# A change to a kernel

A Trainium2 kernel in Tile for eight cores. Each change is traced through the code before it is run; then its result is given, and at the end why.

## The inputs

From the reference program:

~~~python
kernel_name = 'mk_prb_d1_jaxref_r4_0970cb'
_drawn_inputs = setup_float32
def setup_float32(seed: int=0):
    np.random.seed(seed)
    _w = jnp.asarray
    def _L0_attn_setup():
        import jax, jax.numpy as jnp
        import numpy as np
        B, L, D = (2, 512, 256)
        H, HD = (16, 64)
        LD = 64
        key = jax.random.key(0)
        ks = jax.random.split(key, 6)
        s = lambda fan_in: 1.0 / np.sqrt(fan_in)
        x_bld = jax.random.normal(ks[0], (B, L, D), dtype=jnp.float32)
        Wq = jax.random.normal(ks[1], (D, H, HD), dtype=jnp.float32) * s(D)
        Wkv_down = jax.random.normal(ks[2], (D, LD), dtype=jnp.float32) * s(D)
        Wk_up = jax.random.normal(ks[3], (LD, H, HD), dtype=jnp.float32) * s(LD)
        Wv_up = jax.random.normal(ks[4], (LD, H, HD), dtype=jnp.float32) * s(LD)
        Wout = jax.random.normal(ks[5], (H, HD, D), dtype=jnp.float32) * s(H * HD)
        return {'x_bld': x_bld, 'Wq': Wq, 'Wkv_down': Wkv_down, 'Wk_up': Wk_up, 'Wv_up': Wv_up, 'Wout': Wout}
    _L0_attn_in = _L0_attn_setup()
    def _L0_ffn_setup():
        import jax, jax.numpy as jnp
        import numpy as np
        D_MODEL = 256
        key = jax.random.key(0)
        k_x, k_w, k_a1, k_a2 = jax.random.split(key, 4)
        x = jax.random.normal(k_x, (4, 512, D_MODEL), dtype=jnp.float32)
        weight = jax.random.normal(k_w, (D_MODEL, D_MODEL), dtype=jnp.float32) * 0.02
        aux_weight1 = jax.random.normal(k_a1, (D_MODEL, D_MODEL), dtype=jnp.float32) * 0.02
        aux_weight2 = jax.random.normal(k_a2, (D_MODEL, D_MODEL), dtype=jnp.float32) * 0.02
        bias = jnp.zeros((D_MODEL,), dtype=jnp.float32)
        return {'x': x, 'weight': weight, 'aux_weight1': aux_weight1, 'aux_weight2': aux_weight2, 'bias': bias}
    _L0_ffn_in = _L0_ffn_setup()
    _d = {'L0_attn_x_bld': _L0_attn_in['x_bld'], 'L0_attn_Wq': _L0_attn_in['Wq'], 'L0_attn_Wkv_down': _L0_attn_in['Wkv_down'], 'L0_attn_Wk_up': _L0_attn_in['Wk_up'], 'L0_attn_Wv_up': _L0_attn_in['Wv_up'], 'L0_attn_Wout': _L0_attn_in['Wout'], 'L0_ffn_weight': _L0_ffn_in['weight'], 'L0_ffn_aux_weight1': _L0_ffn_in['aux_weight1'], 'L0_ffn_aux_weight2': _L0_ffn_in['aux_weight2'], 'L0_ffn_bias': _L0_ffn_in['bias']}
    _x0 = _d['L0_attn_x_bld']
    _d['L0_attn_x_bld'] = jax.random.normal(jax.random.fold_in(jax.random.key(0), 1), (8, 1024, 256), dtype=_x0.dtype)
    del _x0
    return _d
def setup_float32(seed=0):
    import zlib
    import numpy as np
    out = dict(_drawn_inputs(seed))
    spreads = {'L0_ffn_bias': (0.0, 0.1)}
    factors = {}
    for name, (base, spread) in spreads.items():
        noise = np.random.default_rng([zlib.crc32(name.encode()), seed]).standard_normal(out[name].shape)
        drawn = base * np.exp(spread * noise) if base else spread * noise
        out[name] = jnp.asarray(drawn.astype(out[name].dtype))
    for name, factor in factors.items():
        out[name] = (out[name] * factor).astype(out[name].dtype)
    return out
def setup_inputs():
    return {k: jnp.asarray(v).astype(jnp.bfloat16) for k, v in setup_float32(0).items()}
~~~

## The kernel

This version passes the check below.

~~~python
import concourse.tile as tile
from concourse import bass, mybir
from concourse.libnrt import PhysicalAddress
from concourse.replica_groups import get_dma_mask_from_physical, logical_to_physical_core_id
BF = mybir.dt.bfloat16
F32 = mybir.dt.float32
ACT = mybir.ActivationFunctionType
ALU = mybir.AluOpType
ET = mybir.EngineType
NC = 4
ORDER = (3, 2, 1, 0)
LAST = ORDER[-1]
def input_shard_spec():
    return {"L0_attn_x_bld": (("core_a", "core_b", "hbm"), None, None)}
def kernel(tc, ins, outs):
    nc = tc.nc
    x = ins["L0_attn_x_bld"]
    out = outs[0]
    with (
        tc.sbuf_pool(name="const", bufs=1) as cp,
        tc.sbuf_pool(name="work", bufs=2) as wp,
        tc.sbuf_pool(name="pp", bufs=8) as pp,
        tc.psum_pool(name="ps", bufs=1) as sps,
        tc.psum_pool(name="po", bufs=1) as ops,
        tc.psum_pool(name="pm", bufs=1) as mps,
    ):
        msgs = [[2 * c, 2 * c + 1] for c in ORDER[:-1]] + [[2 * LAST], [2 * LAST + 1]]
        recv = [cp.tile([128, 8, len(m), 256], BF, name=f"recv{i}") for i, m in enumerate(msgs)]
        with tc.collective(replica_groups=[list(range(8))], shared_outs=[r[:] for r in recv], sems=NC + 1) as cc:
            with tc.manual_schedule(engines={ET.PE, ET.Activation, ET.DVE, ET.Pool}):
                body(tc, nc, cc, ins, x, out, recv, cp, wp, pp, sps, ops, mps)
def body(tc, nc, cc, ins, x, out, recv, cp, wp, pp, sps, ops, mps):
    warm = cp.tile([128, 512], BF, name="warm")
    nc.vector.memset(warm[:], 0.0)
    x_sb = cp.tile([128, 8, 256], BF, name="x_sb")
    xr = x[0].rearrange("(t p) d -> p t d", p=128)
    kw_sb = cp.tile([64, 1024], BF, name="kw_sb")
    wv_sb = cp.tile([64, 1024], BF, name="wv_sb")
    wq_sb = cp.tile([128, 2, 1024], BF, name="wq_sb")
    wqr = ins["L0_attn_Wq"].rearrange("(c p) h k -> p c (h k)", p=128)
    wd_sb = cp.tile([128, 2, 2, 64], BF, name="wd_sb")
    wdr = ins["L0_attn_Wkv_down"].rearrange("(c p) l -> p c l", p=128)
    wo_sb = cp.tile([128, 8, 256], BF, name="wo_sb")
    w1_sb = cp.tile([128, 2, 256], BF, name="w1_sb")
    w2_sb = cp.tile([128, 2, 256], BF, name="w2_sb")
    w3_sb = cp.tile([128, 2, 256], BF, name="w3_sb")
    bias_sb = cp.tile([128, 256], BF, name="bias_sb")
    ident = cp.tile([128, 128], BF, name="ident")
    def ld_x(i, eng):
        eng.dma_start(out=x_sb[:, 2 * i:2 * i + 2, :], in_=xr[:, 2 * i:2 * i + 2, :])
    ld_x(3, nc.sync)
    nc.scalar.dma_start(out=kw_sb[:], in_=ins["L0_attn_Wk_up"].rearrange("c h k -> c (h k)"))
    ld_x(0, nc.sync)
    nc.scalar.dma_start(out=wq_sb[:, :, 0:512], in_=wqr[:, :, 0:512])
    ld_x(1, nc.sync)
    nc.scalar.dma_start(out=wd_sb[:, :, 0, :], in_=wdr)
    ld_x(2, nc.sync)
    nc.sync.dma_start(out=wq_sb[:, :, 512:1024], in_=wqr[:, :, 512:1024])
    nc.sync.dma_start(out=wv_sb[:], in_=ins["L0_attn_Wv_up"].rearrange("c h k -> c (h k)"))
    nc.sync.dma_start(out=wo_sb[:], in_=ins["L0_attn_Wout"].rearrange("(j s) k o -> (s k) j o", s=2))
    nc.sync.dma_start(out=w1_sb[:], in_=ins["L0_ffn_weight"].rearrange("(c p) o -> p c o", p=128))
    nc.sync.dma_start(out=w2_sb[:], in_=ins["L0_ffn_aux_weight1"].rearrange("(c p) o -> p c o", p=128))
    nc.sync.dma_start(out=w3_sb[:], in_=ins["L0_ffn_aux_weight2"].rearrange("(c p) o -> p c o", p=128))
    nc.sync.dma_start(out=bias_sb[:], in_=ins["L0_ffn_bias"][None, :].to_broadcast([128, 256]))
    nhalf = cp.tile([128, 2], F32, name="nhalf")
    nc.gpsimd.memset(nhalf[:], -0.5)
    nc.gpsimd.memset(ident[:], 1.0)
    nc.gpsimd.affine_select(out=ident[:], in_=ident[:], pattern=[[-1, 128]], compare_op=ALU.is_equal,
                            fill=0.0, base=0, channel_multiplier=1)
    wkbd = cp.tile([128, 8, 128], BF, name="wkbd")
    wvbd = cp.tile([128, 8, 128], BF, name="wvbd")
    nc.vector.memset(wkbd[:], 0.0)
    nc.vector.memset(wvbd[:], 0.0)
    lat_aug = cp.tile([128, 8, 65], BF, name="lat_aug")
    nc.vector.memset(lat_aug[:, :, 64:65], 1.0)
    flip = [0]
    def stage(shape, dt):
        flip[0] += 1
        n = ("m", "s0", "o", "s1", "s2")[flip[0] % 5]
        return {"m": mps, "o": ops}.get(n, sps).tile(shape, dt, name=n)
    def stage2(shape, dt):
        flip[0] += 1
        return (mps, sps)[flip[0] % 2].tile(shape, dt, name=("m", "s2")[flip[0] % 2])
    def stage_m(shape, dt):
        return ops.tile(shape, dt, name="o")
    def misc(shape, dt):
        return mps.tile(shape, dt, name="m")
    st = cp.tile([128, 8, 6], F32, name="st")
    mv = cp.tile([128, 8, 2], F32, name="mv")
    rstd = cp.tile([128, 8, 1], F32, name="rstd")
    xn = cp.tile([128, 8, 256], BF, name="xn")
    xnT = cp.tile([128, 2, 1024], BF, name="xnT")
    def ln_stats(i):
        for t in (2 * i, 2 * i + 1):
            nc.vector.bn_stats(out=st[:, t, :], in_=x_sb[:, t, :])
            nc.vector.bn_aggr(out=mv[:, t, :], in_=st[:, t, :])
        t2 = slice(2 * i, 2 * i + 2)
        nc.gpsimd.tensor_scalar_add(rstd[:, t2, :], mv[:, t2, 1:2], 1e-5)
        nc.gpsimd.tensor_tensor(out=rstd[:, t2, :], in0=rstd[:, t2, :], in1=nhalf[:, :, None], op=ALU.pow)
    def ln_norm(i, eng):
        for t in (2 * i, 2 * i + 1):
            eng.tensor_scalar(out=xn[:, t, :], in0=x_sb[:, t, :], scalar1=mv[:, t, 0:1],
                              scalar2=rstd[:, t, :], op0=ALU.subtract, op1=ALU.mult)
    def evac(eng, out_, in_):
        if eng == "A":
            nc.scalar.copy(out=out_, in_=in_)
        else:
            nc.vector.tensor_copy(out=out_, in_=in_)
    def xn_t(i, alloc, eng):
        pt = alloc([128, 2, 2, 128], BF)
        for c in range(2):
            for k in range(2):
                nc.tensor.transpose(pt[:, c, k, :], xn[:, 2 * i + k, c * 128:(c + 1) * 128], ident[:])
        evac(eng, xnT[:, :, i * 256:(i + 1) * 256], pt[:].rearrange("p c k q -> p c (k q)"))
    wqT = cp.tile([128, 8, 2, 128], BF, name="wqT")
    wqk = cp.tile([128, 2, 8, 128], BF, name="wqk")
    wvo = cp.tile([128, 8, 256], BF, name="wvo")
    w12T = cp.tile([128, 2, 256], BF, name="w12T")
    w1T = cp.tile([128, 2, 256], BF, name="w1T")
    wf = cp.tile([128, 2, 256], BF, name="wf")
    xf = cp.tile([128, 8, 256], F32, name="xf")
    def kv_t(dst, src, alloc, engs):
        pt = alloc([128, 8, 64], BF)
        for j in range(8):
            nc.tensor.transpose(pt[:, j, :], src[:, j * 128:(j + 1) * 128], ident[0:64, 0:64])
        for a in range(2):
            for s in range(2):
                h = slice(s * 64, s * 64 + 64)
                evac(engs[a], dst[h, 4 * a:4 * a + 4, h], pt[h, 4 * a:4 * a + 4, :])
    def wq_t(jj, alloc, eng):
        pt = alloc([128, 2, 2, 128], BF)
        for k in range(2):
            for c in range(2):
                nc.tensor.transpose(pt[:, k, c, :], wq_sb[:, c, (2 * jj + k) * 128:(2 * jj + k + 1) * 128], ident[:])
        evac(eng, wqT[:, 2 * jj:2 * jj + 2].rearrange("p a b c -> p (a b c)"), pt[:].rearrange("p a b c -> p (a b c)"))
    def wqk_mm(half, c, alloc, eng):
        pw = alloc([128, 4, 128], F32)
        for i in range(4):
            j = 4 * half + i
            nc.tensor.matmul(pw[:, i, :], lhsT=wqT[:, j, c, :], rhs=wkbd[:, j, :], start=True, stop=True)
        evac(eng, wqk[:, c, 4 * half:4 * half + 4, :], pw[:])
    latT = cp.tile([128, 1024], BF, name="latT")
    def lat(i, alloc, engs):
        pl = alloc([128, 384], F32)
        q = slice(i * 256, i * 256 + 256)
        for c in range(2):
            nc.tensor.matmul(pl[:, 0:256], lhsT=wd_sb[:, c, :, :].rearrange("p a l -> p (a l)"),
                             rhs=xnT[:, c, q], start=(c == 0), stop=(c == 1))
        for k in range(2):
            t = 2 * i + k
            for c in range(2):
                nc.tensor.matmul(pl[:, 256 + 64 * k:320 + 64 * k], lhsT=xnT[:, c, t * 128:(t + 1) * 128],
                                 rhs=wd_sb[:, c, 0, :], start=(c == 0), stop=(c == 1))
        evac(engs[0], latT[:, q], pl[:, 0:256])
        evac(engs[1], lat_aug[:, 2 * i:2 * i + 2, 0:64], pl[:, 256:384].rearrange("p (a b) -> p a b", a=2))
    def wvo_mm(i, eng="D"):
        pw = misc([128, 2, 256], F32)
        for k in range(2):
            nc.tensor.matmul(pw[:, k, :], lhsT=wvbd[:, 2 * i + k, :], rhs=wo_sb[:, 2 * i + k, :], start=True, stop=True)
        evac(eng, wvo[:, 2 * i:2 * i + 2], pw[:])
    def w1_t():
        pt = misc([128, 2, 2, 128], BF)
        for c in range(2):
            for k in range(2):
                nc.tensor.transpose(pt[:, k, c, :], w1_sb[:, c, k * 128:(k + 1) * 128], ident[:])
        nc.vector.tensor_copy(out=w1T[:].rearrange("p a b -> p (a b)"), in_=pt[:].rearrange("p a b c -> p (a b c)"))
    def wf_mm(dst, lh, rh):
        pw = misc([128, 2, 256], F32)
        for m in range(2):
            for c in range(2):
                nc.tensor.matmul(pw[:, m, :], lhsT=lh[:, c, m * 128:(m + 1) * 128], rhs=rh[:, c, :],
                                 start=(c == 0), stop=(c == 1))
        nc.vector.tensor_copy(out=dst[:], in_=pw[:])
    hbs = {}
    def ffn_a(i):
        pf = misc([128, 2, 256], F32)
        for k in range(2):
            for c in range(2):
                t = 2 * i + k
                nc.tensor.matmul(pf[:, k, :], lhsT=xnT[:, c, t * 128:(t + 1) * 128], rhs=wf[:, c, :],
                                 start=(c == 0), stop=(c == 1))
        hbs[i] = wp.tile([128, 2, 256], F32, name="hb")
        nc.vector.tensor_add(hbs[i][:], pf[:], bias_sb[:, None, :].to_broadcast([128, 2, 256]))
    def ffn_b(i):
        nc.scalar.activation(out=hbs[i][:], in_=hbs[i][:], func=ACT.Tanh)
        nc.gpsimd.tensor_add(xf[:, 2 * i:2 * i + 2, :], hbs[i][:], x_sb[:, 2 * i:2 * i + 2, :])
    qT = cp.tile([128, NC, 8, 256], BF, name="qT")
    def qproj2(c, j, eng="D", alloc=misc):
        pq = alloc([128, 2, 256], F32)
        for i in range(2):
            for k in range(2):
                nc.tensor.matmul(pq[:, i, :], lhsT=wqk[:, k, j + i, :], rhs=xnT[:, k, c * 256:(c + 1) * 256],
                                 start=(k == 0), stop=(k == 1))
        evac(eng, qT[:, c, j:j + 2, :], pq[:])
    def qproj(c, j, pq):
        for k in range(2):
            nc.tensor.matmul(pq, lhsT=wqk[:, k, j, :], rhs=xnT[:, k, c * 256:(c + 1) * 256],
                             start=(k == 0), stop=(k == 1))
        return lambda: nc.vector.tensor_copy(out=qT[:, c, j, :], in_=pq)
    rall = cp.tile([128, NC, 8, 2, 2], F32, name="rall")
    outt = cp.tile([128, NC, 2, 256], BF, name="outt")
    ons = {c: cp.tile([128, 2, 8, 128], BF, name=f"on{c}") for c in range(NC)}
    oTs = {c: cp.tile([128, 8, 256], BF, name=f"oT{c}") for c in range(NC)}
    def y_half(c, qb):
        py = misc([128, 256], F32)
        for j in range(8):
            nc.tensor.matmul(py[:], lhsT=oTs[c][:, j, qb * 128:(qb + 1) * 128], rhs=wvo[:, j, :],
                             start=(j == 0), stop=(j == 7))
        nc.vector.tensor_add(outt[:, c, qb], py[:], xf[:, 2 * c + qb, :])
    def send(ci, c, tt):
        lo, hi = tt[0] - 2 * c, tt[-1] - 2 * c + 1
        for arm in tc.SwitchCoreId([ET.Pool, ET.SP], n=128):
            me = arm.logical % 8
            base = arm.logical - me
            dst = logical_to_physical_core_id(base, arm.node_id_4)
            dpa = PhysicalAddress.from_phys(dst, node_id=arm.node_id_4)
            if me == 0:
                orr = out.rearrange("b (t p) d -> p b t d", p=128)
                nc.sync.dma_start(out=orr[:, 0, tt[0]:tt[-1] + 1, :], in_=outt[:, c, lo:hi])
            else:
                mask = get_dma_mask_from_physical(arm.pa.phys, dst)
                cc.remote_dma(recv[ci][:, me], outt[:, c, lo:hi], remote_sem=cc.sems[ci],
                              pid=dpa.pnc, routing_id=dpa.rid, dma_engine_mask=mask)
    def receive(ci, tt, engs):
        for arm in tc.SwitchCoreId([ET.Pool, ET.SP, ET.Activation], n=128):
            me = arm.logical % 8
            base = arm.logical - me
            dst = logical_to_physical_core_id(base, arm.node_id_4)
            if me == 0:
                cc.wait_entry_barrier(synchronizes=[recv[ci][:]])
                inc = 0
                for r in range(1, 8):
                    p = logical_to_physical_core_id(base + r, arm.node_id_4)
                    inc += bin(get_dma_mask_from_physical(p, dst)).count("1")
                cc.wait_inc(cc.sems[ci], inc, acquire=[recv[ci][:]])
                orr = out.rearrange("b (t p) d -> p b t d", p=128)
                for i, t in enumerate(tt):
                    engs[i].dma_start(out=orr[:, 1:8, t, :], in_=recv[ci][:, 1:8, i, :])
    sflip = [0]
    def s_part(c, j, g):
        sflip[0] += 1
        n = sflip[0] % (2 if c == LAST else 3)
        sp = sps.tile([128, 2, 512], F32, name=f"s{n}")
        pt = pp.tile([128, 2, 512], BF, name="pt")
        if g < c:
            blocks = [(2 * g, 0, 0), (2 * g + 1, 256, 0)]
            w = 512
        else:
            blocks = [(2 * c, 0, 0), (2 * c + 1, 256, 128)]
            w = 384
        for kb, col, q0 in blocks:
            for s in range(2):
                h = slice(s * 64, s * 64 + 64)
                nc.tensor.matmul(sp[:, s, col:col + 256 - q0], lhsT=latT[h, kb * 128:(kb + 1) * 128],
                                 rhs=qT[h, c, j, q0:256], start=True, stop=True)
        nc.scalar.activation(out=pt[:, :, 0:w], in_=sp[:, :, 0:w], func=ACT.Exp, scale=0.125)
        if g == c:
            v = pt[:].rearrange("p s (b q) -> p s b q", b=2)[:, :, :, 0:128]
            nc.gpsimd.affine_select(out=v, in_=v, pattern=[[0, 2], [0, 2], [1, 128]], compare_op=ALU.is_ge,
                                    fill=0.0, base=0, channel_multiplier=-1)
        return pt, blocks
    pos = {}
    seen = {}
    def pv_part(c, j, pt, blocks):
        first = (c, j) not in pos
        if first:
            pos[c, j] = ops.tile([128, 2, 2, 65], F32, name="o")
            seen[c, j] = 0
        po = pos[c, j]
        for kb, col, q0 in blocks:
            for qb in range(q0 // 128, 2):
                for s in range(2):
                    o = col + qb * 128 - q0
                    nc.tensor.matmul(po[:, qb, s, :], lhsT=pt[:, s, o:o + 128], rhs=lat_aug[:, kb, :],
                                     start=first, stop=True, skip_group_check=True)
                    first = False
        seen[c, j] += 1
        if seen[c, j] == c + 1:
            nc.vector.reciprocal(out=rall[:, c, j], in_=po[:, :, :, 64])
            nc.vector.tensor_mul(ons[c][:, :, j, :].rearrange("p b (s k) -> p b s k", s=2), po[:, :, :, 0:64],
                                 rall[:, c, j][:, :, :, None].to_broadcast([128, 2, 2, 64]))
            return True
        return False
    def tr(items, extra=()):
        pt = misc([128, 2, 2, 256], BF)
        for i, (c, j) in enumerate(items):
            for qb in range(2):
                nc.tensor.transpose(pt[:, 0, i, qb * 128:(qb + 1) * 128], ons[c][:, qb, j, :], ident[:])
        ev = [f(pt[:, 1].bitcast(F32).rearrange("p a b -> p (a b)")) for f in extra]
        for i, (c, j) in enumerate(items):
            nc.vector.tensor_copy(out=oTs[c][:, j, :], in_=pt[:, 0, i, :])
        for e in ev:
            e()
    ws = sps.tile([128, 2, 512], F32, name="s2")
    for _ in range(6):
        nc.tensor.matmul(ws[:, 0, :], lhsT=warm[:, 0:128], rhs=warm[:], start=True, stop=True)
    def dummy(n):
        pd = mps.tile([128, 256], F32, name="m")
        for _ in range(n):
            nc.tensor.matmul(pd[:], lhsT=warm[:, 0:128], rhs=warm[:, 0:256], start=True, stop=True)
    ln_stats(3)
    kv_t(wkbd, kw_sb, stage, "AA")
    wq_t(0, stage, "A")
    wq_t(1, stage, "A")
    ln_stats(0)
    nc.gpsimd.tensor_copy(out=wd_sb[:, :, 1, :], in_=wd_sb[:, :, 0, :])
    ln_norm(3, nc.vector)
    xn_t(3, stage, "A")
    ln_stats(1)
    wqk_mm(0, 0, stage, "A")
    wqk_mm(0, 1, stage, "A")
    ln_norm(0, nc.vector)
    xn_t(0, stage, "A")
    ln_stats(2)
    lat(3, stage, "DD")
    qproj2(3, 0, "A", stage)
    ln_norm(1, nc.vector)
    lat(0, stage, "DD")
    xn_t(1, stage, "A")
    ln_norm(2, nc.vector)
    G = []
    for c in ORDER:
        for j in range(8):
            G += [(c, j, g) for g in [c] + list(range(c))]
    B = [G[i:i + 2] for i in range(0, len(G), 2)]
    nb = len(B)
    start = {c: min(b for b in range(nb) if any(g[0] == c for g in B[b])) for c in ORDER}
    fill = {}
    def L(f, *a):
        return lambda *b: f(*a, *b)
    PRE, MID, POST = 0, 1, 2
    ext = {}
    def put(b, pos, f):
        fill.setdefault((b, pos), []).append(f)
    def place(slots, fs):
        n = len(slots)
        for i, f in enumerate(fs):
            put(*slots[(i * n) // len(fs)], f)
    c1, c2, c3 = (start[c] for c in ORDER[1:])
    put(0, POST, L(lat, 1, misc, "DD"))
    put(0, POST, L(xn_t, 2, stage_m, "D"))
    put(0, POST, L(lat, 2, misc, "DD"))
    put(0, POST, L(wq_t, 2, stage_m, "D"))
    put(1, PRE, L(wq_t, 3, misc, "D"))
    put(1, PRE, L(qproj2, 3, 2, "D", stage_m))
    put(1, POST, L(wqk_mm, 1, 0, misc, "D"))
    put(2, PRE, L(wqk_mm, 1, 1, misc, "D"))
    put(3, POST, L(qproj2, 3, 4))
    put(4, PRE, L(qproj2, 3, 6))
    for k in range(NC - 1):
        for j in range(8):
            ext[ORDER[k], j] = L(qproj, ORDER[k + 1], j)
    place([(b, PRE) for b in range(6, c1 + 1, 2)][:6],
          [L(kv_t, wvbd, wv_sb, misc, "DD"), L(w1_t), L(wvo_mm, 0), L(wf_mm, w12T, w2_sb, w1T), L(wvo_mm, 1),
           L(wf_mm, wf, w12T, w3_sb)])
    sl = [(c1, PRE)]
    for b in range(c1, c2, 3):
        sl += [(b + 1, POST), (b + 2, MID)]
    place(sl, [L(wvo_mm, 2), L(wvo_mm, 3), L(ffn_a, 3), L(ffn_a, 2), L(y_half, 3, 0), L(y_half, 3, 1),
               L(ffn_a, 1), L(ffn_a, 0)])
    for i, d in ((3, 4), (2, 6), (1, 11), (0, 13)):
        put(c1 + d, POST, L(ffn_b, i))
    put(c2 + 2, POST, L(y_half, 2, 0))
    put(c2 + 4, POST, L(y_half, 2, 1))
    put(c3 + 1, MID, L(y_half, 1, 0))
    put(c3 + 2, MID, L(y_half, 1, 1))
    for k, b in ((0, c2), (1, c2 + 7), (2, c3 + 4)):
        c = ORDER[k]
        put(b, POST, L(send, k, c, (2 * c, 2 * c + 1)))
    for k, b in ((0, c2 + 3), (1, c3 + 3), (2, c3 + 5)):
        c = ORDER[k]
        put(b, POST, L(receive, k, (2 * c, 2 * c + 1), (nc.sync, nc.sync)))
    ylast = {}
    def y_last(j):
        if j == 0:
            ylast[0] = sps.tile([128, 2, 256], F32, name="s2")
        for qb in range(2):
            nc.tensor.matmul(ylast[0][:, qb, :], lhsT=oTs[LAST][:, j, qb * 128:(qb + 1) * 128], rhs=wvo[:, j, :],
                             start=(j == 0 and qb == 0), stop=(j == 7), skip_group_check=True)
    pend = {}
    done, ys = [], []
    b = 0
    while b < nb or pend or done or ys:
        if b < nb:
            pend[b] = [(g, s_part(*g)) for g in B[b]]
        pv = sorted(pend.pop(b - 1, []), key=lambda z: (z[0][1], z[0][2] == z[0][0]))
        if done:
            tr(done, [ext[d] for d in done if d in ext])
        yn = [j for (c, j) in done if c == LAST]
        done = []
        for f in fill.pop((b, PRE), []):
            f()
        for i in range(2):
            if i < len(pv):
                (g, (pt, blocks)) = pv[i]
                if pv_part(g[0], g[1], pt, blocks):
                    done.append(g[:2])
            if i == 0:
                for j in ys:
                    y_last(j)
                for f in fill.pop((b, MID), []):
                    f()
        ys = yn
        for f in fill.pop((b, POST), []):
            f()
        b += 1
    assert not fill, fill
    c = LAST
    for qb in range(2):
        nc.vector.tensor_add(outt[:, c, qb], ylast[0][:, qb, :], xf[:, 2 * c + qb, :])
        send(NC - 1 + qb, c, (2 * c + qb,))
    receive(NC - 1, (2 * c,), (nc.sync,))
    receive(NC, (2 * c + 1,), (nc.scalar,))
~~~

## The check

Each version is built for the chip and then run in the instruction-level simulator with its race detector on. The run must end, and the outputs must be finite and agree with the reference within bounds. A version can fail by a data race, a semaphore race, a deadlock, NaN or inf, wrong values, a read of memory that it has not written, or a refusal by the build. The simulator fills memory that was never written with NaN and refuses most reads of bytes that still belong to an earlier tile. Tile gives a tile its slot at its first write; tiles of one tag take their slots in the order in which the code first writes them, while other ready work may be reordered; a deadlock over slots is found when the kernel is built. The race detector takes semaphore waits and drains, with what follows from them, as order. Queue order serves between TensorE's matmuls and transposes, except in the row-tile case below; on another engine it does not order a compute instruction's write after an earlier compute instruction's read, whatever the distance. It also counts as data races, when nothing orders them, two engines on one PSUM bank and 32-partition quadrant, reads included; two matmuls from different row tiles of one tiling mode into one bank and quadrant; and two Pool instructions in which different Q7 cores both read or both write the same 16 partitions, the cores being counted from each operand's start partition. A wait on an engine's compute instruction covers its earlier compute instructions. Most reads of SBUF or PSUM bytes last written under another tensor's name are refused, padding included.

## Change 1, to the kernel above

~~~diff
--- before.py
+++ after.py
@@ -264,7 +264,7 @@
     def pv_part(c, j, pt, blocks):
         first = (c, j) not in pos
         if first:
-            pos[c, j] = ops.tile([128, 2, 2, 65], F32, name="o")
+            pos[c, j] = (misc if c == LAST and j % 2 else stage_m)([128, 2, 2, 65], F32)
             seen[c, j] = 0
         po = pos[c, j]
         for kb, col, q0 in blocks:
@@ -362,8 +362,8 @@
         put(c1 + d, POST, L(ffn_b, i))
     put(c2 + 2, POST, L(y_half, 2, 0))
     put(c2 + 4, POST, L(y_half, 2, 1))
-    put(c3 + 1, MID, L(y_half, 1, 0))
-    put(c3 + 2, MID, L(y_half, 1, 1))
+    put(c3 + 2, MID, L(y_half, 1, 0))
+    put(c3 + 3, MID, L(y_half, 1, 1))
     for k, b in ((0, c2), (1, c2 + 7), (2, c3 + 4)):
         c = ORDER[k]
         put(b, POST, L(send, k, c, (2 * c, 2 * c + 1)))
@@ -371,43 +371,61 @@
         c = ORDER[k]
         put(b, POST, L(receive, k, (2 * c, 2 * c + 1), (nc.sync, nc.sync)))
     ylast = {}
+    def tail_tile():
+        if 0 not in ylast:
+            ylast[0] = sps.tile([128, 2, 512], F32, name="s2")
+        return ylast[0]
     def y_last(j):
-        if j == 0:
-            ylast[0] = sps.tile([128, 2, 256], F32, name="s2")
+        py = tail_tile()[:, 0, :].rearrange("p (b d) -> p b d", b=2)
         for qb in range(2):
-            nc.tensor.matmul(ylast[0][:, qb, :], lhsT=oTs[LAST][:, j, qb * 128:(qb + 1) * 128], rhs=wvo[:, j, :],
+            nc.tensor.matmul(py[:, qb, :], lhsT=oTs[LAST][:, j, qb * 128:(qb + 1) * 128], rhs=wvo[:, j, :],
                              start=(j == 0 and qb == 0), stop=(j == 7), skip_group_check=True)
+    tsl = [0]
+    def tr_last(items):
+        pt = tail_tile()[:, 1, :].bitcast(BF)
+        for (c, j) in items:
+            o = 256 * (tsl[0] % 4)
+            tsl[0] += 1
+            for qb in range(2):
+                nc.tensor.transpose(pt[:, o + qb * 128:o + (qb + 1) * 128], ons[c][:, qb, j, :], ident[:])
+            nc.vector.tensor_copy(out=oTs[c][:, j, :], in_=pt[:, o:o + 256])
     pend = {}
-    done, ys = [], []
+    done, older, ys = [], [], []
     b = 0
-    while b < nb or pend or done or ys:
+    while b < nb or pend or done or older or ys:
         if b < nb:
             pend[b] = [(g, s_part(*g)) for g in B[b]]
         pv = sorted(pend.pop(b - 1, []), key=lambda z: (z[0][1], z[0][2] == z[0][0]))
-        if done:
-            tr(done, [ext[d] for d in done if d in ext])
-        yn = [j for (c, j) in done if c == LAST]
-        done = []
+        if b > nb:
+            older, done = older + done, []
+        last = older and older[0][0] == LAST
+        if older and not last:
+            tr(older, [ext[d] for d in older if d in ext])
+        for j in ys:
+            y_last(j)
+        ys = []
         for f in fill.pop((b, PRE), []):
             f()
+        new = []
         for i in range(2):
             if i < len(pv):
                 (g, (pt, blocks)) = pv[i]
                 if pv_part(g[0], g[1], pt, blocks):
-                    done.append(g[:2])
+                    new.append(g[:2])
             if i == 0:
-                for j in ys:
-                    y_last(j)
+                if last:
+                    tr_last(older)
+                    ys = [j for (c, j) in older]
                 for f in fill.pop((b, MID), []):
                     f()
-        ys = yn
+        done, older = new, done
         for f in fill.pop((b, POST), []):
             f()
         b += 1
     assert not fill, fill
     c = LAST
     for qb in range(2):
-        nc.vector.tensor_add(outt[:, c, qb], ylast[0][:, qb, :], xf[:, 2 * c + qb, :])
+        nc.vector.tensor_add(outt[:, c, qb], tail_tile()[:, 0, 256 * qb:256 * qb + 256], xf[:, 2 * c + qb, :])
         send(NC - 1 + qb, c, (2 * c + qb,))
     receive(NC - 1, (2 * c,), (nc.sync,))
     receive(NC, (2 * c + 1,), (nc.scalar,))
~~~

### Trace

**1. Hunks.**
- `pv_part`: for `c == LAST` and odd `j`, the accumulator comes from `misc` (pool `mps`, tag "m") instead of tag "o".
- `y_half(1, 0)` and `y_half(1, 1)` move from c3+1 and c3+2 to c3+2 and c3+3.
- `tail_tile()`: one s2 tile `[128, 2, 512]` F32, two banks. `y_last` uses row 0.
- `tr_last`: transposes into row 1 viewed as BF, 256-column slots modulo 4, one DVE copy per item.
- Main loop: a new list `older` delays `tr` by one iteration. `y_last` moves to the top and `tr_last` sits after the first `pv_part`.
- Final add: reads `tail_tile()[:, 0, 256*qb:...]`.

**2. Block numbers.** Chunk 3 has 4 groups per j, 32 groups, blocks 0..15. Chunk 2 has 24 groups, blocks 16..27. Chunk 1 has 16, blocks 28..35. Chunk 0 has 8, blocks 36..39. So c1=16, c2=28, c3=36, nb=40. Every chunk boundary is a block boundary, so no `done` list mixes chunks.

**3. How long is the delay?** A head whose last group is in block k finishes in `pv_part` at iteration k+1. It enters `new`, then `done`, then `older` after k+2, so `tr(older, ...)` runs at k+3, formerly k+2.
- (3,0) ends in block 1: tr at 4.
- (3,7) ends in block 15: tr at 18.
- (2,7) has groups 21..23, block 27: tr at 30.
- (1,j) ends in block 28+j: tr at 31+j, so (1,7) at 38.

**4. Does `qT` of the next chunk still arrive before `s_part` reads it?** `s_part` runs at the top of iteration b, ahead of `tr`, so equality would be too late. `qT[2,7]` is written at 18 and read from 26. `qT[1,7]` is written at 30 and read at 35. The tightest is chunk 0: block 36 reads j 0,1 (written 31, 32), 37 reads j 2,3 (33, 34), 38 reads j 4,5 (35, 36), 39 reads j 6,7 (37, 38). The last gap is one iteration and still ahead.

**5. Does each `y_half` come after the full `oTs`?** `y_half(3, ...)` sits at `sl[4]` = (21, MID) and `sl[5]` = (23, POST), after tr at 18. `y_half(2, 0)` is at 30 POST, and tr of (2,7) is at the top of 30. `y_half(1, 0)` is now at 38 MID, after tr at the top of 38; the old place, 37, would have been too early. `y_half(1, 1)` is at 39. The send of chunk 1 is at c3+4 = 40 POST, after both writes of `outt[:, 1]`. Send of chunk 2 is at 35, after 32.

**6. Does `tr` ever get more than one head with an extra?** `tr` gives every extra the same `pt[:, 1]`, so two would collide. Chunks 3, 2 and 1 finish at most one head per block. The merge `older + done` runs only for b > 40, where only chunk 0 is left. One extra per call holds.

**7. Tail by hand.**
- b=37: pv of j 0,1. Older is (1,5), finished at 35... correction by the formula: tr(1,6) is at 37, finished at 35; (1,5) was at 36.
- b=38: pv of j 2,3; tr(1,7).
- b=39: older = [(0,0),(0,1)], `last` true. pv j 4, `tr_last` slots 0,1, `y_half(1,1)`, pv j 5. `ys=[0,1]`.
- b=40: 40 > 40 is false; older = j 2,3. `y_last(0)`, `y_last(1)`, pv j 6, `tr_last` slots 2,3, pv j 7.
- b=41: older = [4,5]+[6,7]. `y_last(2)`, `y_last(3)`; `pv` is empty, yet `i == 0` still enters, so `tr_last` does slots 0..3. `ys=[4..7]`; `new` is empty.
- b=42: the loop runs because `ys` is set; `y_last(4..7)`. It ends afterwards.

All eight heads are transposed and projected once. The fills at 41 POST are popped, so `assert not fill` holds.

**8. Do the accumulation bits survive?** `start=(j == 0 and qb == 0)` clears the written bits of bank 0 of the tile; qb 1 at j=0 then finds them clear and overwrites. Heads come in order 0..7. The transposes between them go to `[:, 1, :]`, byte 2048 of the 4 KiB slot, the other bank. The Trainium skill's PSUM page says a 2-byte transpose clears its bank's bits; that is bank 1, so the partial sums in bank 0 are not affected.

**9. Is the transpose output legal?** `[:, 1, :].bitcast(BF)` turns 512 F32 into 1024 BF. Slot o reaches at most 768+256 = 1024. Input `ons` is BF, as the output is, and every run has 128 elements starting at a multiple of 256 bytes, so pairs are whole words. The copy reads 256 columns, exactly those of its two transposes.

**10. Do PE and DVE collide in bank 1?** In `tr_last` the second head's transposes write the bank from which DVE copies the first head; this alternation is new. Disjoint columns would not help, since the rule is per bank and quadrant. However, both accesses belong to one tile, and Tile serializes same-bank pairs of different engines within a tensor. So the transposes of head two wait for the copy of head one. The reuse of slots 0..3 at 41 is ordered by the same tracking. `manual_schedule` names engines whose order is fixed; nothing printed turns dependency waits off, and the rest of the body relies on them too.

**11. Does that waiting make a cycle?** At 39 DVE's queue holds reciprocal and multiply of j 4, copy j 0, copy j 1. PE's holds pv j 4, transposes j 0, transposes j 1. Each DVE entry needs only earlier PE entries, and each PE entry only earlier DVE entries. No cycle.

**12. Slots.** Tag s2: chunk 0 uses `sflip % 2`, thus s0 and s1; the last s2 tile is from chunk 1, at b ≤ 35, freed by its exp. The tail tile is first written at 39, and nothing on s2 follows it. Tag "m": for chunk 0 `seen == c + 1` is 1, so each accumulator is written and read out inside one `pv_part` call. At 38 the order is tr, `y_half(1,0)`, pv j 3, each closed before the next. Tag "o" sees even heads only, likewise closed. Shape `[128, 2, 2, 65]` F32 is 1040 bytes, one bank. Totals stay 6+1+1 = 8 banks.

**13. Accumulator in "m".** `start=first` on its first matmul clears that bank; the remaining ones overwrite clear columns, then add. Nothing else opens a group in "m" during the call. DVE reads every column written.

**14. Final add.** `[:, 0, 0:256]` and `[:, 0, 256:512]` are what the rearranged `py` writes as b 0 and 1. One PSUM input and one SBUF input; legal. Both are written at 40..42 under this tile.

**15. Weighing.** No fault was found. The riskiest new access is the PE/DVE alternation in bank 1 of the tail tile, closed by Tile's bank tracking within one tensor on `nc.vector.tensor_copy(out=oTs[c][:, j, :], in_=pt[:, o:o + 256])`. Next is `qT[0,7]`, written at 38 and read at 39. The forecast is that the version passes.

Verdict before the run: it passes the check (chance of passing: 88 in 100).

### Result

The version passed the check.

## Why change 1 passed

A near version read memory that it had not written, or went out of bounds:

~~~text
concourse.bass_interp.WorkerFailure: Worker process crashed during simulation: 2 (exit code 1), 3 (exit code 1), 4 (exit code 1), 5 (exit code 1), 6 (exit code 1), 7 (exit code 1), 8 (exit code 1)
Worker 2 raised RuntimeError: Attempt to read data for sbuf tensor oT1_180 (id: 48) accessed memory that's uninitialized
(The other workers' errors are in this exception's `raised`, and on stderr.)
~~~

From that version to this one:

~~~diff
--- before.py
+++ after.py
@@ -363,6 +363,6 @@
     put(c2 + 2, POST, L(y_half, 2, 0))
     put(c2 + 4, POST, L(y_half, 2, 1))
-    put(c3 + 1, MID, L(y_half, 1, 0))
-    put(c3 + 2, MID, L(y_half, 1, 1))
+    put(c3 + 2, MID, L(y_half, 1, 0))
+    put(c3 + 3, MID, L(y_half, 1, 1))
     for k, b in ((0, c2), (1, c2 + 7), (2, c3 + 4)):
         c = ORDER[k]
~~~

The place most easily broken is `y_half` of chunk 1. `older` delays `tr` by one iteration: a head whose last group is in block k finishes in `pv_part` at k+1 and is transposed at k+3, formerly k+2. With `c3` = 36, head (1,7) lies in block 35, so its slice of `oTs[1]` is copied at the top of iteration 38.

`y_half(1, 0)` reads all eight j slices. At `c3 + 1` = 37 only j 0 to 6 have been copied; slice 7 has no writer yet in the traced program, so no dependency can make the read wait. The near version keeps that position, and its message names tensor `oT1`, uninitialized. The message gives no index; slice 7 is likely the one. `put(c3 + 2, MID, L(y_half, 1, 0))` puts the read after `tr` in iteration 38. In the kernel before the change, `tr` of (1,7) ran at the top of 37, ahead of MID, which made `c3 + 1` safe.

The deciding rule comes from the code's issue order and the message: a matmul's read of a tile must follow, in program order, the write of its bytes. `y_half(1, 1)` at 39 still precedes the chunk's `send` at 40.

On a chip. No chip run of this version is shown, and a pass in the simulator leaves that open.

The trace in hindsight. The forecast was right. Step 5 decided it: tr of (1,7) at the top of 38, `y_half(1, 0)` at 38 MID, and "the old place, 37, would have been too early", which the near run confirms. Step 11 is false where it says "each PE entry only earlier DVE entries": the `pv_part` matmuls of j 4 read `pt`, written by the Activation exp and masked by Pool's `affine_select`, and the transposes read `ident`, written by Pool. No cycle follows, since that exp waits on PE matmuls issued earlier. Step 10 rests partly on a guess about `manual_schedule` ("nothing printed turns dependency waits off"). The pass settles, for the simulator only, the bank 1 alternation; the slots of tags "m" and "s2" were settled when the kernel was built.

To carry over. When a software pipeline gains one iteration of delay, recompute the iteration in which each producer's last slice is written, and compare it with every consumer placed at a hard-coded iteration, including the position within that iteration.
